# A change to a kernel

A Trainium2 kernel in raw Bass. Each change is traced through the code before it is run; then its result is given, and at the end why.

## The inputs

From the reference program:

~~~python
kernel_name = 'mk_early_fusion_d1_tok_img1024_r4_4797b3'
~~~

The reference program's inputs, by name, type and shape:

~~~text
x: float32 [16, 3, 96, 96]
txt: float32 [16, 128, 256]
L0_tok_W_lin: float32 [256, 768]
L0_tok_b_lin: float32 [256]
L0_tok_class_token: float32 [1, 1, 256]
L0_tok_position_embeddings: float32 [1, 37, 256]
L0_attn_Wq: float32 [256, 256]
L0_attn_Wk: float32 [256, 64]
L0_attn_Wv: float32 [256, 64]
L0_attn_Wo: float32 [256, 256]
L0_ffn_w1: float32 [1024, 256]
L0_ffn_conv_w: float32 [1024, 1, 3]
L0_ffn_conv_b: float32 [1024]
L0_ffn_w2: float32 [256, 1024]
~~~

## The kernel

This version passes the check below. Parts that the changes do not touch are left out, as marked.

~~~python
import numpy as np
from contextlib import ExitStack
import concourse.bass as bass
from concourse import mybir
F32 = mybir.dt.float32
BF16 = mybir.dt.bfloat16
F32R = mybir.dt.float32r
U16 = mybir.dt.uint16
I8 = mybir.dt.int8
ALU = mybir.AluOpType
ACT = mybir.ActivationFunctionType
AX = mybir.AxisListType
B = 16
CH, IMG, PATCH = 3, 96, 16
# ... lines 15 to 17 left out
SEQ = 1 + NPATCH + TXT
D = 256
HQ, HKV, HD = 16, 4, 16
REP = HQ // HKV
HALF_WINDOW = 32
HID = 1024
LN_EPS = 1e-5
QMAX = 127.0
CLIP_MIN = 1e-5
MAGIC = 12582912.0
NEG = -1e30
PAIRS = B // 2
T = 2 * SEQ
NT = 3
TT = T // NT
KD = D // 128
MH = HID // 128
QB = 30
NB = T // QB
QP = REP * QB
KW = QB + 2 * HALF_WINDOW
# ... lines 39 to 41 left out
VS = 2 * HD
QK = HKV * HD
# ... lines 44 to 50 stand in the diff
NPIX = B * GRID * IMG
FIRST_B = 4
FIRST_PIX = FIRST_B * GRID * IMG
FIRST_HALF = 128 * PATCH + HALFP
NTOK = B * NPATCH
TOKT = -(-NTOK // 128)
LAST_TOK = NTOK - 128 * (TOKT - 1)
# ... lines 58 to 60 left out
def tok_pieces(s):
    out = []
    for b in range(B):
        lo, hi = max(NPATCH * b, 128 * s), min(NPATCH * (b + 1), 128 * (s + 1))
        if lo < hi:
            t, row = ((0, 1), (1, SEQ - TT + 1))[b % 2]
            out.append((lo - 128 * s, hi - lo, b // 2, t, row + lo - NPATCH * b))
    return out
def tok_tiles(n):
    return [s for s in range(TOKT) if any(p[2] == n for p in tok_pieces(s))]
C_ID = 0
C_REST = 128
C_ROPE = C_REST
C_KVM = C_ROPE + NT * 2 * HD
C_MAGIC = C_KVM + HKV
C_HOT = C_MAGIC + 1
C_END = C_HOT + 128 + NPATCH
V_PARTS = [(j, t) for j in range(NB) for t in range(NT)
# ... lines 79 to 84 stand in the diff
TURN_K = (-7, -3)
SCORES = tuple(Q * j for j in range(NB))
SHIFT = tuple(Q * j + 4 for j in range(NB))
TURN_P = tuple(Q * j + 6 for j in range(NB))
CONTEXT = tuple(Q * j + 8 for j in range(NB))
CTX_END = [CONTEXT[js[-1]] for js in GROUPS]
TURN_CTX = tuple(q + 3 for q in CTX_END)
SELECT = tuple(q + 7 for q in CTX_END)
# ... lines 93 to 101 stand in the diff
KEEP_K = (-6, -2)
EXP = tuple(Q * j + 4 for j in range(NB))
# ... lines 104 to 114 stand in the diff
ADD_ATT = tuple(q + 12 for q in CTX_END)
VAR2 = (61,)
# ... lines 117 to 139 stand in the diff
    c = np.zeros((128, C_END), np.float32)
    c[:, C_ID:C_ID + 128] = np.eye(128, dtype=np.float32)
    for kv in range(HKV):
        for part in range(2):
            c[QK * part + HD * kv:QK * part + HD * (kv + 1), C_KVM + kv] = 1.0
    c[:, C_MAGIC] = MAGIC
    at = np.arange(C_END - C_HOT)
    c[at % NPATCH, C_HOT + at] = 1.0
# ... lines 148 to 165 left out
def build(nc, x, txt, w_lin, b_lin, cls, pos, wq, wk, wv, wo, w1, conv_w, conv_b, w2, consts, maskbits, out):
    with ExitStack() as ctx:
        def sb(name, shape, dt=F32):
            return ctx.enter_context(nc.sbuf_tensor(name, shape, dt))
        def sem(name):
            return ctx.enter_context(nc.semaphore(name))
        def sems(name, n):
            return [sem(f"{name}{k}") for k in range(n)]
        def carve(region, offset, rows, shape, dt=F32):
            size = int(np.prod(shape))
            cols = {F32: size, BF16: size // 2, I8: size // 4}[dt]
            view = region[0:rows, offset:offset + cols]
            if dt != F32:
                view = view.bitcast(dt)
            names = "abcd"[:len(shape)]
            if len(shape) > 1:
                view = view.rearrange(f"p ({' '.join(names)}) -> p {' '.join(names)}", **dict(zip(names, shape)))
            return view, offset + cols
        cst = sb("cst", [128, C_END])
        ident = cst[:, C_ID:C_ID + 128]
        rope_tab = cst[0:TT, C_ROPE:C_KVM].rearrange("p (t s h) -> p t s h", t=NT, s=2)
        kvmask = cst[:, C_KVM:C_KVM + HKV]
        magic = cst[:, C_MAGIC:C_MAGIC + 1]
# ... lines 189 to 192 left out
        ones = sb("ones", [128, 128])
        half_neg = sb("half_neg", [TT, NT])
        wqk = sb("wqk", [128, KD, QKC + QK])
        wo_sb = sb("wo_sb", [128, 2, D])
        cw = sb("cw", [128, MH, 3])
        cb = sb("cb", [128, MH])
        w1T = sb("w1T", [128, KD, HID])
        w2T = sb("w2T", [128, MH, D], BF16)
        w1s = sb("w1s", [128, 1])
        w2s = sb("w2s", [128, 1])
        wabs = sb("wabs", [128, 2])
        wstat = sb("wstat", [128, 8])
# ... lines 205 to 212 stand in the diff
        diag, at = carve(shared, at, TT, [T])
        w1n = sb("w1n", [128, MH, D])
        w2n = sb("w2n", [128, 2, HID])
        lin = sb("lin", [128, MH * D])
        wlin, at = carve(lin, 0, 128, [2, CH * PATCH * PATCH])
        w1q, at = carve(lin, 0, 128, [MH, D], BF16)
        w2q, at = carve(lin, at, 128, [2, HID], BF16)
        wlT = sb("wlT", [KROWS, HALFP, D])
        posb = sb("posb", [POSR, D])
        clsb = sb("clsb", [1, 2, D])
        wq_in = sb("wq_in", [128, KD, QC])
        wv_in = sb("wv_in", [128, KD, QK])
        tokp = sb("tokp", [128, 2, D])
# ... lines 226 to 230 left out
        xn = sb("xn", [TT, NT, D])
        xnT = sb("xnT", [128, KD, T])
        qk = sb("qk", [TT, NT, QKC + QK])
# ... lines 234 to 236 left out
        qsp = sb("qsp", [TT, NT, ROW])
        q_hl = [sb(f"q_hl{i}", [128, T, REP]) for i in range(2)]
        kbd = [sb(f"kbd{i}", [128, 2, HKV, T]) for i in range(2)]
        vw = [sb(f"vw{i}", [KW, NB, VS, HKV]) for i in range(2)]
        mx = sb("mx", [QP, 4, HKV])
        pr = sb("pr", [QP, 3, HKV * KW])
# ... lines 243 to 251 left out
        am1 = sb("am1", [TT, 4, NT])
        xT_hi = sb("xT_hi", [128, KD, T])
        xT_lo = sb("xT_lo", [128, KD, T])
        am2 = sb("am2", [TT, 4, NT])
# ... lines 256 to 261 stand in the diff
        img_in, img_rest = sems("img_in", CH), sems("img_rest", CH)
        txt_first, txt_rest = sem("txt_first"), sem("txt_rest")
        tok_in = sems("tok_in", TOKT)
        cls_made, cls_moved = sem("cls_made"), sem("cls_moved")
        zeroed, v_ones = sem("zeroed"), sem("v_ones")
        identb_made, neg_made = sem("identb_made"), sem("neg_made")
        wl_turned, wl_kept, wl_kept2 = sem("wl_turned"), sem("wl_kept"), sem("wl_kept2")
        wq_ordered = sem("wq_ordered")
        tok_summed, tok_kept = sem("tok_summed"), sem("tok_kept")
        w_absed, w_sumall, w_ternary, w_turned, w_kept = (sem(s) for s in (
            "w_absed", "w_sumall", "w_ternary", "w_turned", "w_kept"))
        setup_chain = sem("setup_chain")
        stats1, aggr1, var1, rstd1, xn_made = (sem(s) for s in ("stats1", "aggr1", "var1", "rstd1", "xn_made"))
        xn_turned, xn_kept = sem("xn_turned"), sem("xn_kept")
        qk_done, qk_kept = sem("qk_done"), sem("qk_kept")
        rope_parts, roped, q_high, q_split = sems("rope_parts", NT), sems("roped", NT), sems("q_high", NT), sems("q_split", NT)
        q_turned, q_kept, k_turned, k_kept = sem("q_turned"), sem("q_kept"), sem("k_turned"), sem("k_kept")
        v_in = sems("v_in", 2)
        scored, maxed, shifted, exped = sem("scored"), sem("maxed"), sem("shifted"), sem("exped")
        p_turned, p_kept, ctx_done = sem("p_turned"), sem("p_kept"), sem("ctx_done")
        ctx_kept, ctx_turned, sums_inv, ctx_normed = (sem(s) for s in (
            "ctx_kept", "ctx_turned", "sums_inv", "ctx_normed"))
        ctx_picked, sel_kept, wo_done, h1_made = sem("ctx_picked"), sem("sel_kept"), sem("wo_done"), sem("h1_made")
        stats2, aggr2, var2, rstd2, xn2_made = (sem(s) for s in ("stats2", "aggr2", "var2", "rstd2", "xn2_made"))
        max1, clip1, scale1, undo1, x_rounded, xs_made = (sem(s) for s in (
            "max1", "clip1", "scale1", "undo1", "x_rounded", "xs_made"))
# ... lines 288 to 295 stand in the diff
        out_v = out.rearrange("(n b) s d -> n (b s) d", b=2).rearrange("n (t p) d -> n p t d", t=NT)
        txt_v = txt.rearrange("(n b) s d -> b s n d", b=2)
# ... lines 298 to 310 left out
        def wait_inputs(eng, n):
# ... lines 312 to 314 left out
            eng.wait_ge(cls_made, 1)
            eng.wait_ge(cls_moved, 16)
            for s in tok_tiles(n):
                eng.wait_ge(tok_in[s], 16 * len(tok_pieces(s)))
        block = ctx.enter_context(nc.Block())
        @block.sync
        def _(sp):
# ... lines 322 to 372 left out
            sp.wait_ge(stored, 16 * PAIRS)
        @block.gpsimd
        def _(pool):
# ... lines 376 to 381 left out
            nc.gpsimd.memset(ones[:, :], 1.0).then_inc(v_ones, 1)
# ... lines 383 to 386 left out
            def norm1(n):
# ... lines 388 to 391 left out
                for t in range(NT):
                    o = nc.gpsimd.tensor_scalar(xn[:, t, :], h[:, n, t, :], mv1[:, t, 0:1], rs1[:, t:t + 1],
                                                ALU.subtract, ALU.mult)
                o.then_inc(xn_made, 1)
            def rope(n, t):
                heads = HQ + HKV
# ... lines 398 to 405 stand in the diff
                nc.gpsimd.tensor_tensor(rsn[:, :].rearrange("p (h d) -> p h d", h=heads), q_v,
                                        rope_tab[:, t, 1, :].unsqueeze(1).to_broadcast([TT, heads, HD]),
                                        ALU.mult).then_inc(rope_parts[t], 1)
                pool.wait_ge(rope_parts[t], n + 1)
                for e in range(2):
                    o = nc.gpsimd.tensor_tensor(qkr[:, e::2], rc[:, e::2], rsn[:, 1 - e::2], ALU.add)
                o.then_inc(roped[t], 1)
                pool.wait_ge(roped[t], n + 1)
                if n:
                    pool.wait_ge(q_turned if t < NT - 1 else k_turned, NT * n if t < NT - 1 else 2 * n)
                    if t < NT - 1:
                        pool.wait_ge(k_turned, 2 * n)
                r_v = qkr[:, :].rearrange("p (g c) -> p g c", c=QK)
                s_v = qsp[:, t, 0:2 * QKC].rearrange("p (g a c) -> p g a c", a=2, c=QK)
                nc.gpsimd.tensor_scalar(s_v[:, :, 0, :].bitcast(F32R), r_v, 1.0, 1.0, ALU.mult, ALU.mult)
                nc.gpsimd.tensor_scalar(qsp[:, t, 2 * QKC:].bitcast(F32R), qkr[:, QC:], 1.0, 1.0,
                                        ALU.mult, ALU.mult).then_inc(q_high[t], 1)
                pool.wait_ge(q_high[t], n + 1)
                nc.gpsimd.tensor_tensor(s_v[:, :, 1, :].bitcast(F32R), r_v, s_v[:, :, 0, :],
                                        ALU.subtract).then_inc(q_split[t], 1)
            def norm2(n):
# ... lines 427 to 429 left out
                pool.wait_ge(rstd2, n + 1)
                for t in range(NT):
# ... lines 432 to 453 stand in the diff
            lin_v = w_lin.rearrange("(t p) f -> t p f", p=128)
            for t in range(2):
                act.dma_start(wlin[:, t, :], lin_v[t]).then_inc(wlin_in, 16)
            act.dma_start(clsb[:, 0, :], cls[0, :, :]).then_inc(cls_in, 16)
            act.dma_start(clsb[:, 1, :], pos[0, 0:1, :]).then_inc(cls_in, 16)
            act.dma_start(posb[0:NPATCH, :], pos[0, 1:, :]).then_inc(pos_in, 16)
            act.dma_start(posb[NPATCH:POSR, :], b_lin.unsqueeze(0)).then_inc(pos_in, 16)
# ... lines 461 to 464 left out
            act.dma_start(wqk[:, :, QC:QKC], wk.rearrange("(k p) n -> p k n", p=128)).then_inc(wqk_in, 16)
            act.dma_start(wv_in[:, :, :], wv.rearrange("(k p) n -> p k n", p=128)).then_inc(wqk_in, 16)
            act.dma_start(mask_sb[:, :], maskbits).then_inc(mask_in, 16)
            wo_v = wo.rearrange("(v c e h) d -> e c v h d", v=HKV, c=2, e=2)
            for e in range(2):
                for c in range(2):
                    for kv in range(HKV):
                        r0 = QK * e + HD * kv
                        act.dma_start(wo_sb[r0:r0 + HD, c, :], wo_v[e, c, kv]).then_inc(wts_in, 16)
            for s in range(2):
# ... lines 475 to 510 stand in the diff
                g = NB * n + j
                act.wait_ge(shifted, g + 1)
                if g >= 3:
                    act.wait_ge(p_turned, g - 2)
                nc.scalar.activation(pr[:, g % 3, :], S_BANKS[g % 2][0:QP, 0:HKV * KW], ACT.Exp,
                                     scale=HD ** -0.5).then_inc(exped, 1)
            def keep_p(n, j):
# ... lines 518 to 521 left out
                nc.scalar.copy(pT[:, g % 3, :], PT_BANK[0:KW, 0:HKV * QP]).then_inc(p_kept, 1)
            def keep_ctx(n, k):
# ... lines 524 to 527 left out
                nc.scalar.copy(ctxT[:, 0:len(js) * QP], C_BANK[:, 0:len(js) * QP]).then_inc(ctx_kept, 1)
            def keep_sel(n, k):
                js = GROUPS[k]
                act.wait_ge(ctx_picked, NG * n + k + 1)
                if n and k == 0:
# ... lines 533 to 544 stand in the diff
                    act.wait_ge(up_done, MH * n)
                for k in range(KD):
                    o = nc.scalar.copy(xT_hi[:, k, :].bitcast(F32R), Z_BANKS[k][:, 0:T])
                o.then_inc(x_high, 1)
# ... lines 549 to 568 stand in the diff
                if s < 2:
                    nc.scalar.copy(w1T[:, s, :].bitcast(F32R), src).then_inc(w_kept, 1)
                else:
                    nc.scalar.copy(w2T[:, :, (s - 2) * 128:(s - 1) * 128],
                                   src.rearrange("p (m d) -> p m d", m=MH)).then_inc(w_kept, 1)
            for q in range(FIRST, LAST):
# ... lines 575 to 586 left out
                for n, _ in due(q, HIGH_X):
                    high_x(n)
                for n, m in due(q, MID):
                    mid(n, m)
# ... lines 591 to 606 stand in the diff
            def link(o):
                link_count[0] += 1
                o.then_inc(setup_chain, 1)
                dve.wait_ge(setup_chain, link_count[0])
            dve.wait_ge(ident_in, 16)
# ... lines 612 to 648 stand in the diff
                    dve.wait_ge(xn_made, n)
                for t in range(NT):
# ... lines 651 to 653 left out
                for t in range(NT):
                    o = nc.vector.bn_aggr(mv1[:, t, :], st1[:, t, :])
# ... lines 656 to 661 stand in the diff
                if g >= 4:
                    dve.wait_ge(shifted, g - 3)
                nc.vector.tensor_reduce(mx[:, g % 4, :].bitcast(F32R),
                                        S_BANKS[g % 2][0:QP, 0:HKV * KW].rearrange("p (k c) -> p k c", k=HKV),
                                        axis=AX.X, op=ALU.max).then_inc(maxed, 1)
            def norm(n, k):
# ... lines 668 to 670 left out
                nc.vector.reciprocal(rcp[:, 0:cnt * HKV], src[:, :, HD]).then_inc(sums_inv, 1)
                dve.wait_ge(sums_inv, NG * n + k + 1)
                nc.vector.tensor_tensor(ctxn[:, 0:cnt, :].rearrange("p c (v d) -> p (c v) d", d=HD), src[:, :, 0:HD],
                                        rcp[:, 0:cnt * HKV].unsqueeze(2).to_broadcast([QP, cnt * HKV, HD]),
                                        ALU.mult).then_inc(ctx_normed, 1)
            def add_att(n, t):
                dve.wait_ge(wo_done, NT * n + t + 1)
                nc.vector.tensor_tensor(h[:, n, t, :], N_BANK[0:TT, 0:D], h[:, n, t, :], ALU.add).then_inc(h1_made, 1)
                dve.wait_ge(h1_made, NT * n + t + 1)
                nc.vector.bn_stats(st2[:, t, :], h[:, n, t, :]).then_inc(stats2, 1)
            def var_2(n):
# ... lines 682 to 688 left out
                nc.vector.tensor_scalar(ve2[:, :], mv2[:, :, 1], LN_EPS, None, ALU.add).then_inc(var2, 1)
            def max_x(n):
                dve.wait_ge(xn2_made, n + 1)
                if n:
                    dve.wait_ge(x_rounded, n)
                    dve.wait_ge(xs_made, n)
                nc.vector.tensor_reduce(am1[:, 0, :], xn2[:, :, :], axis=AX.X, op=ALU.max,
                                        apply_absolute_value=True).then_inc(max1, 1)
                dve.wait_ge(max1, n + 1)
                nc.vector.tensor_scalar(am1[:, 1, :], am1[:, 0, :], CLIP_MIN, 1.0 / QMAX, ALU.max, ALU.mult).then_inc(clip1, 1)
                dve.wait_ge(clip1, n + 1)
                nc.vector.reciprocal(am1[:, 2, :], am1[:, 1, :]).then_inc(scale1, 1)
                nc.vector.tensor_scalar(am1[:, 3, :], am1[:, 1, :], w1s[0:TT, 0:1], None, ALU.mult).then_inc(undo1, 1)
            def low_x(n):
                dve.wait_ge(x_high, n + 1)
                if n:
                    dve.wait_ge(up_done, MH * n)
                for k in range(KD):
                    o = nc.vector.tensor_tensor(xT_lo[:, k, :].bitcast(F32R), Z_BANKS[k][:, 0:T], xT_hi[:, k, :],
                                                ALU.subtract)
                o.then_inc(x_low, 1)
            def taps(n, m):
                z_v = Z_BANKS[m % 2][:, 0:T].rearrange("p (b s) -> p b s", b=2)
                u_v = u[:, m, :].rearrange("p (b s) -> p b s", b=2)
                dve.wait_ge(mid_tap, MH * n + m + 1)
                nc.vector.scalar_tensor_tensor(out=u_v[:, :, 1:SEQ], in0=z_v[:, :, 0:S1], scalar=cw[:, m, 0:1],
                                               in1=u_v[:, :, 1:SEQ], op0=ALU.mult, op1=ALU.add).then_inc(left_tap, 1)
# ... lines 716 to 734 stand in the diff
                    dve.wait_ge(ffn_added, NT * n)
                nc.vector.tensor_reduce(am2[:, 0, :], Z_BANKS[0][0:TT, 0:NT * 128].rearrange("p (t c) -> p t c", t=NT),
                                        axis=AX.X, op=ALU.max).then_inc(max2, 1)
                dve.wait_ge(max2, n + 1)
                nc.vector.tensor_scalar(am2[:, 1, :], am2[:, 0, :], 2 * CLIP_MIN, 1.0 / QMAX, ALU.max, ALU.mult).then_inc(clip2, 1)
                dve.wait_ge(clip2, n + 1)
                nc.vector.reciprocal(am2[:, 2, :], am2[:, 1, :]).then_inc(scale2, 1)
                nc.vector.tensor_scalar(am2[:, 3, :], am2[:, 1, :], w2s[0:TT, 0:1], None, ALU.mult).then_inc(undo2, 1)
                dve.wait_ge(scale2, n + 1)
                if n:
                    dve.wait_ge(scale_spread, n)
                for t in range(NT):
# ... lines 747 to 759 stand in the diff
                if t == 0:
                    dve.wait_ge(undo2, n + 1)
                nc.vector.scalar_tensor_tensor(out=h[:, n, t, :], in0=Z_BANKS[t % 2][0:TT, 0:D], scalar=am2[:, 3, t:t + 1],
                                               in1=h[:, n, t, :], op0=ALU.mult, op1=ALU.add).then_inc(ffn_added, 1)
            for q in range(FIRST, LAST):
# ... lines 765 to 767 left out
                    norm(n, k)
                for n, t in due(q, ADD_ATT):
# ... lines 770 to 775 stand in the diff
                    max_x(n)
                for n, _ in due(q, LOW_X):
# ... lines 778 to 800 stand in the diff
            pe.wait_ge(wlin_in, 32)
            for s in range(4):
                dt, px0 = s // 2, 4 * (s % 2)
                for n in range(4):
                    o = nc.tensor.transpose(WL_BANKS[s][0:KROWS, n * 128:(n + 1) * 128], wlin[:, dt, px0 + n::HALFP], ident)
                o.then_inc(wl_turned, 1)
            def patch(s):
# ... lines 808 to 815 stand in the diff
                    nc.tensor.matmul(dst, img[:, at:at + PATCH * (rows - 1) + 1:PATCH], wlT[:, px, :],
                                     start=(px == 0), stop=False)
                shift = C_HOT + 128 * s % NPATCH
                nc.tensor.matmul(dst, cst[0:POSR, shift:shift + rows], posb[:, :],
                                 start=False, stop=True).then_inc(tok_summed, 1)
# ... lines 821 to 826 left out
            patch(0)
# ... lines 828 to 841 stand in the diff
                    o = nc.tensor.transpose(dst[:, m * 128:(m + 1) * 128], src, identb[:, :])
                o.then_inc(w_turned, 1)
            def turn_xn(n, k):
                if k == 0:
# ... lines 846 to 884 stand in the diff
                if j == 0:
                    pe.wait_ge(k_kept, 2 * (n + 1))
# ... lines 887 to 951 left out
            def turn_xs(n):
# ... lines 953 to 955 left out
                else:
                    pe.wait_ge(w_kept, 4)
                    pe.wait_ge(tok_kept, TOKT)
# ... lines 959 to 963 left out
            def up(n, m):
                if m < 2:
                    pe.wait_ge(x_low, n + 1)
                else:
                    pe.wait_ge(conv_done, MH * n + m - 1)
                dst = Z_BANKS[m % 2][:, 0:T]
# ... lines 970 to 973 left out
                o.then_inc(up_done, 1)
# ... lines 975 to 987 stand in the diff
                    o = nc.tensor.matmul(Z_BANKS[t % 2][0:TT, 0:D], gq[:, m, t * TT:(t + 1) * TT], w2T[:, m, :],
                                         start=(m == 0), stop=(m == MH - 1))
                o.then_inc(down_done, 1)
# ... lines 991 to 1052 left out
~~~

## The check

Each version is built for the chip and then run in the instruction-level simulator with its race detector on. The run must end, and the outputs must be finite and agree with the reference within bounds. A version can fail by a data race, a semaphore race, a deadlock, NaN or inf, wrong values, a read of memory that it has not written, or a refusal by the build. The simulator fills memory that was never written with NaN and refuses most reads of bytes that still belong to an earlier tile. The race detector takes semaphore waits and drains, with what follows from them, as order. Queue order serves between TensorE's matmuls and transposes, except in the row-tile case below; on another engine it does not order a compute instruction's write after an earlier compute instruction's read, whatever the distance. It also counts as data races, when nothing orders them, two engines on one PSUM bank and 32-partition quadrant, reads included; two matmuls from different row tiles of one tiling mode into one bank and quadrant; and two Pool instructions in which different Q7 cores both read or both write the same 16 partitions, the cores being counted from each operand's start partition. A wait on an engine's compute instruction covers its earlier compute instructions. Most reads of SBUF or PSUM bytes last written under another tensor's name are refused, padding included.

## Change 1, to the kernel above

~~~diff
--- before.py
+++ after.py
@@ -44,7 +44,6 @@
 QC = REP * QK
 QKC = QC + QK
 ROW = 2 * QKC + QK
-HALFC = MH // 2
 S1 = SEQ - 1
 KROWS = 2 * CH * PATCH
 HALFP = PATCH // 2
@@ -79,6 +78,7 @@
            if key_start(j) < TT * (t + 1) and key_start(j) + KW > TT * t]
 Q = 4
 STEP = Q * NB
+NP = MH // 2
 TURN_XN = (-43, -41)
 PROJECT = (-39, -35, -31)
 TURN_Q = (-27, -19, -11)
@@ -93,9 +93,9 @@
 OUT_PROJ = tuple(q + 11 for q in CTX_END)
 TURN_XS = (74,)
 UP = tuple(80 + 2 * m for m in range(MH))
-TURN_MAX = (104,)
-SPREAD = (106,)
-DOWN = (112, 114, 116)
+TURN_MAX = (107,)
+SPREAD = (109,)
+DOWN = (114, 116, 117)
 KEEP_XN = (-42, -40)
 KEEP_QK = (-38, -34, -30)
 KEEP_Q = (-26, -18, -10)
@@ -104,11 +104,9 @@
 KEEP_P = tuple(Q * j + 6 for j in range(NB))
 KEEP_CTX = tuple(q + 1 for q in CTX_END)
 KEEP_SEL = tuple(q + 8 for q in CTX_END)
-QUANT_X = (68,)
 HIGH_X = (75,)
 MID = tuple(81 + 2 * m for m in range(MH))
-TANH = (90, 97)
-CONV_G = (109, 110)
+TANH = tuple(86 + 4 * p for p in range(NP))
 STATS1 = (-52,)
 MAX_S = tuple(Q * j + 1 for j in range(NB))
 NORM = tuple(q + 4 for q in CTX_END)
@@ -117,23 +115,25 @@
 MAX_X = (66,)
 LOW_X = (76,)
 TAPS = tuple(82 + 2 * m for m in range(MH))
-SILU = (92, 98)
-SCALE2 = (105,)
-QUANT_G = (107, 108)
-ADD_FFN = (113, 115, 117)
+SILU = tuple(88 + 4 * p for p in range(NP))
+MAX_G = tuple(90 + 4 * p for p in range(NP))
+SCALE2 = (108,)
+QUANT_G = (110, 111, 112, 113)
+ADD_FFN = (115, 117, 118)
 NORM1 = (-47,)
 ROPE = (-37, -30, -22)
 NORM2 = (62,)
-DEQUANT_X = (69,)
+QUANT_X = (69,)
+CONV_G = (111, 112, 113, 114)
 LOAD_V = (-33,)
-STORE = (118,)
+STORE = (119,)
 FIRST, LAST = -52, (PAIRS - 1) * STEP + 120
-PATCHES = (-30, 0, 12, 24)
-KEEP_PATCH = (-29, 1, 13, 25)
-ABS_W, TERNARY = (-26, -22), (-14, -6)
-SUM_W = -20
-TURN_W = (2, 14, 26, 34)
-KEEP_W = (3, 15, 27, 35)
+PATCHES = (-29, 3, 11, 19)
+KEEP_PATCH = tuple(q + 1 for q in PATCHES)
+ABS_W, SUM_W = (4, 8), 15
+TERNARY = (18, 22, 26, 30, 34, 38)
+TURN_W = (31, 33, 43, 45)
+KEEP_W = (33, 35, 45, 47)
 def due(q, times):
     return [(n, k) for n in range(PAIRS) for k, t in enumerate(times) if t + STEP * n == q]
 def constants():
@@ -205,8 +205,8 @@
         shared = sb("shared", [128, NPIX + HALFP])
         img = shared[0:KROWS, :]
         u, at = carve(shared, 0, 128, [MH, T])
-        th, at = carve(shared, at, 128, [HALFC, T])
-        gm, at = carve(shared, at, 128, [3, T])
+        th, at = carve(shared, at, 128, [2, 2, T])
+        gm, at = carve(shared, at, 128, [NP + 1, T])
         g8, at = carve(shared, at, 128, [MH, T], I8)
         gq, at = carve(shared, at, 128, [MH, T], BF16)
         xn2, at = carve(shared, at, TT, [NT, D])
@@ -256,6 +256,14 @@
         banks = [ctx.enter_context(nc.psum_tensor(f"bank{k}", [128, 512], F32)) for k in range(8)]
         S_BANKS, PT_BANK, C_BANK, N_BANK, F_BANK, Z_BANKS = banks[0:2], *banks[2:6], banks[6:8]
         WL_BANKS = [*S_BANKS, PT_BANK, C_BANK]
+        def xn_bank(n, k):
+            return F_BANK if n else (F_BANK, C_BANK)[k]
+        def qk_bank(n, t):
+            return F_BANK if n else (N_BANK, PT_BANK, S_BANKS[0])[t]
+        def q_bank(n, t):
+            return F_BANK if n else (S_BANKS[1], F_BANK, C_BANK)[t]
+        def k_bank(n, part):
+            return F_BANK if n else (N_BANK, PT_BANK)[part]
         ident_in, wlin_in, consts_in, pos_in, cls_in, wqk_in = (sem(s) for s in (
             "ident_in", "wlin_in", "consts_in", "pos_in", "cls_in", "wqk_in"))
         wts_in, w12_in, mask_in = sem("wts_in"), sem("w12_in"), sem("mask_in")
@@ -288,8 +296,8 @@
         xs_turned, x_high, x_low = sem("xs_turned"), sem("x_high"), sem("x_low")
         up_done, mid_tap, left_tap, conv_done, tanhed, silued = (sem(s) for s in (
             "up_done", "mid_tap", "left_tap", "conv_done", "tanhed", "silued"))
-        half_maxed, g_maxed, max_turned, max2, clip2, scale2, undo2, diag_made = (sem(s) for s in (
-            "half_maxed", "g_maxed", "max_turned", "max2", "clip2", "scale2", "undo2", "diag_made"))
+        piece_maxed, g_maxed, max_turned, max2, clip2, scale2, undo2, diag_made = (sem(s) for s in (
+            "piece_maxed", "g_maxed", "max_turned", "max2", "clip2", "scale2", "undo2", "diag_made"))
         scale_spread, g_scaled, g_kept, down_done, ffn_added = (sem(s) for s in (
             "scale_spread", "g_scaled", "g_kept", "down_done", "ffn_added"))
         stored = sem("stored")
@@ -398,8 +406,10 @@
                 pool.wait_ge(qk_kept, NT * n + t + 1)
                 if t:
                     pool.wait_ge(q_split[t - 1], n + 1)
+                elif n > 1:
+                    pool.wait_ge(q_split[NT - 1], n)
                 elif n:
-                    pool.wait_ge(q_split[NT - 1], n)
+                    pool.wait_ge(q_split[0], 1)
                 q_v = qk[:, t, 0:QKC].rearrange("p (h d) -> p h d", h=heads)
                 nc.gpsimd.tensor_tensor(rc[:, :].rearrange("p (h d) -> p h d", h=heads), q_v,
                                         rope_tab[:, t, 0, :].unsqueeze(1).to_broadcast([TT, heads, HD]), ALU.mult)
@@ -432,22 +442,36 @@
                     o = nc.gpsimd.tensor_scalar(xn2[:, t, :], h[:, n, t, :], mv2[:, t, 0:1], rs2[:, t:t + 1],
                                                 ALU.subtract, ALU.mult)
                 o.then_inc(xn2_made, 1)
-            def dequant_x(n):
+            def quant_x(n):
+                pool.wait_ge(scale1, n + 1)
+                for t in range(NT):
+                    o = nc.gpsimd.tensor_scalar(xn2[:, t, :], xn2[:, t, :], am1[:, 2, t:t + 1], MAGIC,
+                                                ALU.mult, ALU.add)
+                o.then_inc(x_rounded, 1)
+                pool.wait_ge(undo1, n + 1)
                 pool.wait_ge(x_rounded, n + 1)
-                pool.wait_ge(undo1, n + 1)
                 for t in range(NT):
                     o = nc.gpsimd.tensor_scalar(xn2[:, t, :], xn2[:, t, :], MAGIC, am1[:, 3, t:t + 1],
                                                 ALU.subtract, ALU.mult)
                 o.then_inc(xs_made, 1)
+            def conv_g(n, p):
+                ms = slice(2 * p, 2 * p + 2)
+                pool.wait_ge(g_scaled, NP * n + p + 1)
+                if n:
+                    pool.wait_ge(down_done, NT * n)
+                nc.gpsimd.tensor_copy(gq[:, ms, :], g8[:, ms, :]).then_inc(g_kept, 1)
             for q in range(FIRST, LAST):
                 for n, _ in due(q, NORM1):
                     norm1(n)
                 for n, _ in due(q, NORM2):
                     norm2(n)
-                for n, _ in due(q, DEQUANT_X):
-                    dequant_x(n)
+                for n, _ in due(q, QUANT_X):
+                    quant_x(n)
+                for n, p in due(q, CONV_G):
+                    conv_g(n, p)
                 for n, t in due(q, ROPE):
-                    rope(n, t)
+                    if n or t == 0:
+                        rope(n, t)
         @block.scalar
         def _(act):
             act.dma_start(cst[:, 0:C_REST], consts[:, 0:C_REST]).then_inc(ident_in, 16)
@@ -475,36 +499,43 @@
                 act.wait_ge(wl_turned, 2 * s + 1)
                 nc.scalar.copy(wlT[:, 4 * 0:4, s * 128:(s + 1) * 128],
                                WL_BANKS[2 * s][0:KROWS, :].rearrange("p (x d) -> p x d", x=4)).then_inc(wl_kept, 1)
+            def keep_patch(s):
+                rows = 128 if s < TOKT - 1 else LAST_TOK
+                act.wait_ge(tok_summed, s + 1)
+                if s >= 2:
+                    act.wait_ge(tok_in[s - 2], 16 * len(tok_pieces(s - 2)))
+                nc.scalar.copy(tokp[0:rows, s % 2, :], Z_BANKS[s % 2][0:rows, 0:D]).then_inc(tok_kept, 1)
             act.wait_ge(wqk_in, 16 * 3)
             for k in range(KD):
                 nc.scalar.copy(wqk[:, k, 0:QC].rearrange("p (r v h) -> p v r h", r=REP, v=HKV),
                                wq_in[:, k, :].rearrange("p (v r h) -> p v r h", r=REP, v=HKV))
             nc.scalar.copy(wqk[:, :, QKC:].rearrange("p k (h v) -> p k h v", v=HKV),
                            wv_in[:, :, :].rearrange("p k (v h) -> p k h v", v=HKV)).then_inc(wq_ordered, 1)
+            keep_patch(0)
             act.wait_ge(consts_in, 16)
             def keep_xn(n, k):
                 act.wait_ge(xn_turned, KD * n + k + 1)
                 if n:
                     act.wait_ge(qk_done, NT * n)
-                nc.scalar.copy(xnT[:, k, :], F_BANK[:, 0:T]).then_inc(xn_kept, 1)
+                nc.scalar.copy(xnT[:, k, :], xn_bank(n, k)[:, 0:T]).then_inc(xn_kept, 1)
             def keep_qk(n, t):
                 act.wait_ge(qk_done, NT * n + t + 1)
                 if n:
                     act.wait_ge(rope_parts[t], n)
                     act.wait_ge(v_in[(n - 1) % 2], 16 * len(V_PARTS) * ((n - 1) // 2 + 1))
-                nc.scalar.copy(qk[:, t, :], F_BANK[0:TT, 0:QKC + QK]).then_inc(qk_kept, 1)
+                nc.scalar.copy(qk[:, t, :], qk_bank(n, t)[0:TT, 0:QKC + QK]).then_inc(qk_kept, 1)
             def keep_q(n, t):
                 act.wait_ge(q_turned, NT * n + t + 1)
                 if n >= 2:
                     act.wait_ge(scored, NB * (n - 1))
                 nc.scalar.copy(q_hl[n % 2][:, t * TT:(t + 1) * TT, :].bitcast(F32R),
-                               F_BANK[:, 0:REP * TT].rearrange("p (r c) -> p c r", r=REP)).then_inc(q_kept, 1)
+                               q_bank(n, t)[:, 0:REP * TT].rearrange("p (r c) -> p c r", r=REP)).then_inc(q_kept, 1)
             def keep_k(n, part):
                 act.wait_ge(k_turned, 2 * n + part + 1)
                 if n >= 2:
                     act.wait_ge(scored, NB * (n - 1))
                 for kv in range(HKV):
-                    o = nc.scalar.activation(kbd[n % 2][:, part, kv, :].bitcast(F32R), F_BANK[:, 0:T], ACT.Copy,
+                    o = nc.scalar.activation(kbd[n % 2][:, part, kv, :].bitcast(F32R), k_bank(n, part)[:, 0:T], ACT.Copy,
                                              scale=kvmask[:, kv:kv + 1])
                 o.then_inc(k_kept, 1)
             def exp(n, j):
@@ -533,12 +564,6 @@
                     act.wait_ge(wo_done, NT * n)
                 nc.scalar.copy(ctxP[:, :, js[0] * QB:(js[-1] + 1) * QB],
                                N_BANK[:, 0:len(js) * QP // 2].rearrange("p (q c) -> p c q", c=2)).then_inc(sel_kept, 1)
-            def quant_x(n):
-                act.wait_ge(scale1, n + 1)
-                for t in range(NT):
-                    o = nc.scalar.activation(xn2[:, t, :], xn2[:, t, :], ACT.Identity, bias=magic[0:TT, :],
-                                             scale=am1[:, 2, t:t + 1])
-                o.then_inc(x_rounded, 1)
             def high_x(n):
                 act.wait_ge(xs_turned, n + 1)
                 if n:
@@ -549,20 +574,15 @@
             def mid(n, m):
                 act.wait_ge(up_done, MH * n + m + 1)
                 if n:
-                    act.wait_ge(g_scaled, 2 * (n - 1) + m // HALFC + 1)
+                    act.wait_ge(g_scaled, NP * (n - 1) + m // 2 + 1)
                 nc.scalar.activation(u[:, m, :], Z_BANKS[m % 2][:, 0:T], ACT.Identity, bias=cb[:, m:m + 1],
                                      scale=cw[:, m, 1:2]).then_inc(mid_tap, 1)
-            def tanh(n, c):
-                act.wait_ge(conv_done, MH * n + HALFC * (c + 1))
-                if n or c:
-                    act.wait_ge(silued, 2 * n + c)
-                nc.scalar.activation(th[:, :, :], u[:, HALFC * c:HALFC * (c + 1), :], ACT.Tanh,
+            def tanh(n, p):
+                act.wait_ge(conv_done, MH * n + 2 * p + 2)
+                if n or p >= 2:
+                    act.wait_ge(silued, NP * n + p - 1)
+                nc.scalar.activation(th[:, p % 2, :, :], u[:, 2 * p:2 * p + 2, :], ACT.Tanh,
                                      scale=0.5).then_inc(tanhed, 1)
-            def conv_g(n, c):
-                act.wait_ge(g_scaled, 2 * n + c + 1)
-                if n:
-                    act.wait_ge(down_done, NT * n)
-                nc.scalar.copy(gq[:, HALFC * c:HALFC * (c + 1), :], g8[:, HALFC * c:HALFC * (c + 1), :]).then_inc(g_kept, 1)
             def keep_ternary(s):
                 act.wait_ge(w_turned, s + 1)
                 src = Z_BANKS[s % 2][:, :].bitcast(BF16)
@@ -591,16 +611,16 @@
                 for n, j in due(q, KEEP_P):
                     keep_p(n, j)
                 for n, part in due(q, KEEP_K):
-                    keep_k(n, part)
-                for n, _ in due(q, QUANT_X):
-                    quant_x(n)
-                for n, c in due(q, TANH):
-                    tanh(n, c)
-                for n, c in due(q, CONV_G):
-                    conv_g(n, c)
+                    if n or part == 0:
+                        keep_k(n, part)
+                for n, p in due(q, TANH):
+                    tanh(n, p)
                 for s, t in enumerate(KEEP_W):
                     if t == q:
                         keep_ternary(s)
+                for s, t in enumerate(KEEP_PATCH):
+                    if t == q:
+                        keep_patch(s + 1)
         @block.vector
         def _(dve):
             link_count = [0]
@@ -612,37 +632,33 @@
             nc.vector.tensor_copy(identb[:, :], ident).then_inc(identb_made, 1)
             nc.vector.tensor_scalar(neg_id[:, :].bitcast(F32R), ident[0:QP, 0:QP], -1.0, None,
                                     ALU.mult).then_inc(neg_made, 1)
-            dve.wait_ge(cls_in, 32)
-            nc.vector.tensor_tensor(h[0:1, :, 0, :], clsb[:, 0:1, :].to_broadcast([1, PAIRS, D]),
-                                    clsb[:, 1:2, :].to_broadcast([1, PAIRS, D]), ALU.add).then_inc(cls_made, 1)
             for s in range(2):
                 dve.wait_ge(wl_turned, 2 * s + 2)
                 nc.vector.tensor_copy(wlT[:, 4:8, s * 128:(s + 1) * 128],
                                       WL_BANKS[2 * s + 1][0:KROWS, :].rearrange("p (x d) -> p x d", x=4)).then_inc(wl_kept2, 1)
-            def keep_patch(s):
-                rows = 128 if s < TOKT - 1 else LAST_TOK
-                dve.wait_ge(tok_summed, s + 1)
-                if s >= 2:
-                    dve.wait_ge(tok_in[s - 2], 16 * len(tok_pieces(s - 2)))
-                nc.vector.tensor_copy(tokp[0:rows, s % 2, :], Z_BANKS[s % 2][0:rows, 0:D]).then_inc(tok_kept, 1)
-            keep_patch(0)
+            dve.wait_ge(cls_in, 32)
+            nc.vector.tensor_tensor(h[0:1, :, 0, :], clsb[:, 0:1, :].to_broadcast([1, PAIRS, D]),
+                                    clsb[:, 1:2, :].to_broadcast([1, PAIRS, D]), ALU.add).then_inc(cls_made, 1)
             def abs_w(n):
                 dve.wait_ge(w12_in, 32)
                 w = (w1n, w2n)[n]
                 nc.vector.tensor_reduce(wabs[:, n:n + 1], w[:, :, :], axis=AX.XY, op=ALU.add,
                                         apply_absolute_value=True).then_inc(w_absed, 1)
-            def ternary(n):
-                if n == 0:
+            def ternary(n, part):
+                w, tern = ((w1n, w1q), (w2n, w2q))[n]
+                if n == 0 and part == 0:
                     dve.wait_ge(w_sumall, 1)
-                    link(nc.vector.tensor_scalar(wstat[:, 0:2], PT_BANK[:, 0:2], 1.0 / (HID * D), CLIP_MIN,
+                    link(nc.vector.tensor_scalar(wstat[:, 0:2], Z_BANKS[1][:, 0:2], 1.0 / (HID * D), CLIP_MIN,
                                                  ALU.mult, ALU.max))
                     nc.vector.tensor_scalar(w1s[:, :], wstat[:, 0:1], 1.0, None, ALU.mult)
                     nc.vector.tensor_scalar(w2s[:, :], wstat[:, 1:2], 0.5, None, ALU.mult)
                     link(nc.vector.reciprocal(wstat[:, 2:4], wstat[:, 0:2]))
-                w, tern = ((w1n, w1q), (w2n, w2q))[n]
-                link(nc.vector.tensor_scalar(w[:, :, :], w[:, :, :], wstat[:, 2 + n:3 + n], MAGIC, ALU.mult, ALU.add))
-                link(nc.vector.tensor_scalar(w[:, :, :], w[:, :, :], MAGIC, 1.0, ALU.subtract, ALU.min))
-                nc.vector.tensor_scalar(tern[:, :, :], w[:, :, :], -1.0, None, ALU.max).then_inc(w_ternary, 1)
+                if part == 0:
+                    link(nc.vector.tensor_scalar(w[:, :, :], w[:, :, :], wstat[:, 2 + n:3 + n], MAGIC, ALU.mult, ALU.add))
+                elif part == 1:
+                    link(nc.vector.tensor_scalar(w[:, :, :], w[:, :, :], MAGIC, 1.0, ALU.subtract, ALU.min))
+                else:
+                    nc.vector.tensor_scalar(tern[:, :, :], w[:, :, :], -1.0, None, ALU.max).then_inc(w_ternary, 1)
             def stats1_of(n):
                 wait_inputs(dve, n)
                 if n:
@@ -656,6 +672,36 @@
                 o.then_inc(aggr1, 1)
                 dve.wait_ge(aggr1, n + 1)
                 nc.vector.tensor_scalar(ve1[:, :], mv1[:, :, 1], LN_EPS, None, ALU.add).then_inc(var1, 1)
+            def rope_first(t):
+                heads = HQ + HKV
+                rot, swap, both = pr[0:TT, 0, 0:QKC], pr[0:TT, 1, 0:QKC], pr[0:TT, 2, 0:QKC]
+                dve.wait_ge(qk_kept, t + 1)
+                if t == 2:
+                    dve.wait_ge(q_split[1], 1)
+                q_v = qk[:, t, 0:QKC].rearrange("p (h d) -> p h d", h=heads)
+                nc.vector.tensor_tensor(rot.rearrange("p (h d) -> p h d", h=heads), q_v,
+                                        rope_tab[:, t, 0, :].unsqueeze(1).to_broadcast([TT, heads, HD]), ALU.mult)
+                nc.vector.tensor_tensor(swap.rearrange("p (h d) -> p h d", h=heads), q_v,
+                                        rope_tab[:, t, 1, :].unsqueeze(1).to_broadcast([TT, heads, HD]),
+                                        ALU.mult).then_inc(rope_parts[t], 1)
+                dve.wait_ge(rope_parts[t], 1)
+                for e in range(2):
+                    o = nc.vector.tensor_tensor(both[:, e::2], rot[:, e::2], swap[:, 1 - e::2], ALU.add)
+                o.then_inc(roped[t], 1)
+                dve.wait_ge(roped[t], 1)
+                r_v = both.rearrange("p (g c) -> p g c", c=QK)
+                s_v = qsp[:, t, 0:2 * QKC].rearrange("p (g a c) -> p g a c", a=2, c=QK)
+                nc.vector.tensor_copy(s_v[:, :, 0, :].bitcast(F32R), r_v)
+                nc.vector.tensor_copy(qsp[:, t, 2 * QKC:].bitcast(F32R), both[:, QC:]).then_inc(q_high[t], 1)
+                dve.wait_ge(q_high[t], 1)
+                nc.vector.tensor_tensor(s_v[:, :, 1, :].bitcast(F32R), r_v, s_v[:, :, 0, :],
+                                        ALU.subtract).then_inc(q_split[t], 1)
+            def keep_k_first():
+                dve.wait_ge(k_turned, 2)
+                for kv in range(HKV):
+                    o = nc.vector.tensor_scalar(kbd[0][:, 1, kv, :].bitcast(F32R), k_bank(0, 1)[:, 0:T],
+                                                kvmask[:, kv:kv + 1], None, ALU.mult)
+                o.then_inc(k_kept, 1)
             def max_s(n, j):
                 g = NB * n + j
                 dve.wait_ge(scored, g + 1)
@@ -716,19 +762,21 @@
                 dve.wait_ge(left_tap, MH * n + m + 1)
                 nc.vector.scalar_tensor_tensor(out=u_v[:, :, 0:S1], in0=z_v[:, :, 1:SEQ], scalar=cw[:, m, 2:3],
                                                in1=u_v[:, :, 0:S1], op0=ALU.mult, op1=ALU.add).then_inc(conv_done, 1)
-            def silu(n, c):
-                ms = slice(HALFC * c, HALFC * (c + 1))
-                dve.wait_ge(tanhed, 2 * n + c + 1)
-                nc.vector.scalar_tensor_tensor(out=u[:, ms, :], in0=th[:, :, :], scalar=1.0, in1=u[:, ms, :],
+            def silu(n, p):
+                ms = slice(2 * p, 2 * p + 2)
+                dve.wait_ge(tanhed, NP * n + p + 1)
+                nc.vector.scalar_tensor_tensor(out=u[:, ms, :], in0=th[:, p % 2, :, :], scalar=1.0, in1=u[:, ms, :],
                                                op0=ALU.add, op1=ALU.mult).then_inc(silued, 1)
-                dve.wait_ge(silued, 2 * n + c + 1)
-                if n and c == 0:
+            def max_g(n, p):
+                dve.wait_ge(silued, NP * n + p + 1)
+                if n and p == 0:
                     dve.wait_ge(max_turned, n)
-                nc.vector.tensor_reduce(gm[:, c, :], u[:, ms, :].rearrange("p m t -> p t m"), axis=AX.X, op=ALU.max,
-                                        apply_absolute_value=True).then_inc(half_maxed, 1)
-                if c:
-                    dve.wait_ge(half_maxed, 2 * n + 2)
-                    nc.vector.tensor_tensor(gm[:, 2, :], gm[:, 0, :], gm[:, 1, :], ALU.max).then_inc(g_maxed, 1)
+                nc.vector.tensor_reduce(gm[:, p, :], u[:, 2 * p:2 * p + 2, :].rearrange("p m t -> p t m"), axis=AX.X,
+                                        op=ALU.max, apply_absolute_value=True).then_inc(piece_maxed, 1)
+                if p == NP - 1:
+                    dve.wait_ge(piece_maxed, NP * (n + 1))
+                    nc.vector.tensor_reduce(gm[:, NP, :], gm[:, 0:NP, :].rearrange("p m t -> p t m"), axis=AX.X,
+                                            op=ALU.max).then_inc(g_maxed, 1)
             def scale_2(n):
                 dve.wait_ge(max_turned, n + 1)
                 if n:
@@ -747,13 +795,13 @@
                     o = nc.vector.tensor_scalar(diag[:, t * TT:(t + 1) * TT], ident[0:TT, 0:TT], am2[:, 2, t:t + 1],
                                                 None, ALU.mult)
                 o.then_inc(diag_made, 1)
-            def quant_g(n, c):
-                ms = slice(HALFC * c, HALFC * (c + 1))
+            def quant_g(n, p):
+                ms = slice(2 * p, 2 * p + 2)
                 dve.wait_ge(scale_spread, n + 1)
                 if n:
-                    dve.wait_ge(g_kept, 2 * (n - 1) + c + 1)
+                    dve.wait_ge(g_kept, NP * (n - 1) + p + 1)
                 nc.vector.tensor_tensor(g8[:, ms, :], u[:, ms, :],
-                                        Z_BANKS[1][:, 0:T].unsqueeze(1).to_broadcast([128, HALFC, T]),
+                                        Z_BANKS[1][:, 0:T].unsqueeze(1).to_broadcast([128, 2, T]),
                                         ALU.mult).then_inc(g_scaled, 1)
             def add_ffn(n, t):
                 dve.wait_ge(down_done, NT * n + t + 1)
@@ -770,6 +818,12 @@
                     add_att(n, t)
                 for n, _ in due(q, STATS1):
                     stats1_of(n)
+                for n, t in due(q, ROPE):
+                    if n == 0 and t:
+                        rope_first(t)
+                for n, part in due(q, KEEP_K):
+                    if n == 0 and part:
+                        keep_k_first()
                 for n, _ in due(q, VAR2):
                     var_2(n)
                 for n, _ in due(q, MAX_X):
@@ -778,23 +832,22 @@
                     low_x(n)
                 for n, m in due(q, TAPS):
                     taps(n, m)
-                for n, c in due(q, SILU):
-                    silu(n, c)
+                for n, p in due(q, SILU):
+                    silu(n, p)
+                for n, p in due(q, MAX_G):
+                    max_g(n, p)
                 for n, _ in due(q, SCALE2):
                     scale_2(n)
-                for n, c in due(q, QUANT_G):
-                    quant_g(n, c)
+                for n, p in due(q, QUANT_G):
+                    quant_g(n, p)
                 for n, t in due(q, ADD_FFN):
                     add_ffn(n, t)
-                for s, t in enumerate(KEEP_PATCH):
-                    if t == q:
-                        keep_patch(s + 1)
                 for n, t in enumerate(ABS_W):
                     if t == q:
                         abs_w(n)
-                for n, t in enumerate(TERNARY):
+                for s, t in enumerate(TERNARY):
                     if t == q:
-                        ternary(n)
+                        ternary(s // 3, s % 3)
         @block.tensor
         def _(pe):
             pe.wait_ge(ident_in, 16)
@@ -808,8 +861,6 @@
                 rows = 128 if s < TOKT - 1 else LAST_TOK
                 if s >= 2:
                     pe.wait_ge(tok_kept, s - 1)
-                if s == TOKT - 1:
-                    pe.wait_ge(w_kept, 1)
                 dst = Z_BANKS[s % 2][0:rows, 0:D]
                 for px in range(HALFP):
                     at = HALFP + px + s * 128 * PATCH
@@ -828,14 +879,15 @@
             pe.wait_ge(wq_ordered, 1)
             def sum_weights():
                 pe.wait_ge(w_absed, 2)
+                pe.wait_ge(tok_kept, TOKT - 1)
                 pe.wait_ge(v_ones, 1)
-                nc.tensor.matmul(PT_BANK[:, 0:2], ones[:, :], wabs[:, :], start=True, stop=True).then_inc(w_sumall, 1)
+                nc.tensor.matmul(Z_BANKS[1][:, 0:2], ones[:, :], wabs[:, :], start=True, stop=True).then_inc(w_sumall, 1)
             def turn_ternary(s):
                 pe.wait_ge(identb_made, 1)
                 pe.wait_ge(w_ternary, 1 if s < 2 else 2)
                 if s >= 2:
                     pe.wait_ge(w_kept, s - 1)
-                pe.wait_ge(tok_kept, min(TOKT, s + 3))
+                pe.wait_ge(tok_kept, TOKT)
                 dst = Z_BANKS[s % 2][:, :].bitcast(BF16)
                 for m in range(MH):
                     src = w1q[:, m, s * 128:(s + 1) * 128] if s < 2 else w2q[:, s - 2, m * 128:(m + 1) * 128]
@@ -846,39 +898,42 @@
                     pe.wait_ge(xn_made, n + 1)
                     if n:
                         pe.wait_ge(k_kept, 2 * n)
-                else:
+                elif n:
                     pe.wait_ge(xn_kept, KD * n + k)
                 for t in range(NT):
-                    o = nc.tensor.transpose(F_BANK[:, t * TT:(t + 1) * TT], xn[:, t, k * 128:(k + 1) * 128],
+                    o = nc.tensor.transpose(xn_bank(n, k)[:, t * TT:(t + 1) * TT], xn[:, t, k * 128:(k + 1) * 128],
                                             ident[0:TT, 0:TT])
                 o.then_inc(xn_turned, 1)
             def project(n, t):
                 if t == 0:
                     pe.wait_ge(xn_kept, KD * (n + 1))
-                else:
+                elif n:
                     pe.wait_ge(qk_kept, NT * n + t)
                 for k in range(KD):
-                    o = nc.tensor.matmul(F_BANK[0:TT, 0:QKC + QK], xnT[:, k, t * TT:(t + 1) * TT], wqk[:, k, :],
+                    o = nc.tensor.matmul(qk_bank(n, t)[0:TT, 0:QKC + QK], xnT[:, k, t * TT:(t + 1) * TT], wqk[:, k, :],
                                          start=(k == 0), stop=(k == KD - 1))
                 o.then_inc(qk_done, 1)
             def turn_q(n, t):
                 pe.wait_ge(q_split[t], n + 1)
                 if t == 0:
                     pe.wait_ge(qk_kept, NT * (n + 1))
-                else:
+                elif n:
                     pe.wait_ge(q_kept, NT * n + t)
                 for r in range(REP):
-                    o = nc.tensor.transpose(F_BANK[:, r * TT:(r + 1) * TT], qsp[:, t, 2 * QK * r:2 * QK * (r + 1)],
+                    o = nc.tensor.transpose(q_bank(n, t)[:, r * TT:(r + 1) * TT], qsp[:, t, 2 * QK * r:2 * QK * (r + 1)],
                                             ident[0:TT, 0:TT])
                 o.then_inc(q_turned, 1)
             def turn_k(n, part):
-                if part == 0:
+                if n == 0:
+                    for t in range(NT):
+                        pe.wait_ge(q_split[t], 1)
+                elif part == 0:
                     pe.wait_ge(q_kept, NT * (n + 1))
                 else:
                     pe.wait_ge(k_kept, 2 * n + part)
                 at = 2 * QC + QK * part
                 for t in range(NT):
-                    o = nc.tensor.transpose(F_BANK[:, t * TT:(t + 1) * TT], qsp[:, t, at:at + 2 * QK], ident[0:TT, 0:TT])
+                    o = nc.tensor.transpose(k_bank(n, part)[:, t * TT:(t + 1) * TT], qsp[:, t, at:at + 2 * QK], ident[0:TT, 0:TT])
                 o.then_inc(k_turned, 1)
             def scores(n, j):
                 g = NB * n + j
@@ -975,13 +1030,13 @@
             def turn_max(n):
                 pe.wait_ge(g_maxed, n + 1)
                 for t in range(NT):
-                    o = nc.tensor.transpose(Z_BANKS[0][0:TT, t * 128:(t + 1) * 128], gm[:, 2, t * TT:(t + 1) * TT], ident)
+                    o = nc.tensor.transpose(Z_BANKS[0][0:TT, t * 128:(t + 1) * 128], gm[:, NP, t * TT:(t + 1) * TT], ident)
                 o.then_inc(max_turned, 1)
             def spread(n):
                 pe.wait_ge(diag_made, n + 1)
                 nc.tensor.matmul(Z_BANKS[1][:, 0:T], ones[0:TT, :], diag, start=True, stop=True).then_inc(scale_spread, 1)
             def down(n, t):
-                pe.wait_ge(g_kept, 2 * (n + 1))
+                pe.wait_ge(g_kept, NP * (n + 1))
                 if t == 2:
                     pe.wait_ge(ffn_added, NT * n + 1)
                 for m in range(MH):
~~~

### Trace

1. Diff order.
   - `HALFC` goes and `NP = 4` comes. The schedule tuples, patch times and weight times move.
   - `th` becomes [2,2,T] and `gm` [NP+1,T], both in `shared`.
   - Pair 0 gets its own banks for xn, qk, q and k.
   - `half_maxed` becomes `piece_maxed`. `rope` has a new n=1 wait.
   - Pool takes `quant_x` (fused with dequant) and `conv_g`. ScalarE takes `keep_patch` (buffer `tokp`, semaphore `tok_kept`).
   - Tanh, silu, max and quant run in four pieces.
   - VectorE takes `rope_first` (scratch in `pr`) and `keep_k_first`. The cls add moves and `ternary` is split in three.
   - TensorE: `patch` loses a `w_kept` wait, `sum_weights` moves to Z_BANKS[1], `turn_ternary` waits for all of `tok_kept`, `turn_max` reads row NP of `gm`, and `down` changes its count.

2. Space. TT = T/3, and QB = 30 divides T. `REP * TT` columns must fit 512, so T ≤ 384. `shared` has 16·6·96+8 = 9224 columns. The printed carves are u 8T, th 4T, gm 5T, g8 2T, gq 4T, xn2 768 and diag T, or 24T+768. TXT is left out. T is even and a multiple of 30, so T ≤ 360 and the sum is at most 9408. At T = 330 it is 8688, and at 360 it would overflow. With SEQ = 37+TXT a multiple of 15, TXT is 128 for T = 330 and 143 for T = 360. The first is the natural size and fits, so NB = 11 and STEP = 44 below.

3. Pair 0 banks on the write side. Do early overwrites lose data?
   - xn goes to F and C. `project(0,0)` waits `xn_kept` 2, so both are read before `turn_q(0,1)` reuses F and `turn_q(0,2)` reuses C.
   - qk goes to N, PT and S0. `turn_q(0,0)` waits `qk_kept` 3, so `turn_k` may reuse N and PT, and `scores(0,0)` S0.
   - The WL banks were read into `wlT`. Every patch reads `wlT`, but the waits ahead of `patch(0)` (821 to 826) are left out.
   - q(0,0) in S1 and q(0,2) in C are read by ScalarE before `keep_k(0,0)`. `scores` at j == 0 waits `k_kept` 2, which needs both that and the VectorE increment. PT, N, C, S1 and F are all free from there.

4. Is `k_kept`, now raised by two engines, a semaphore race? Increments 1 and 2 are unordered, but the only waits they serve ask for 2. `turn_k` for n == 0 no longer waits on it. Increment 3 comes from `keep_k(1,0)`, after `k_turned` 3, and TensorE reaches that only after `turn_xn(1,0)` waited `k_kept` 2. No wait has two possible providers.

5. `rope_first`.
   - `pr` is [120,3,4·94=376] at QB = 30, and TT = 110 with QKC = 320 fits.
   - The rope table and `kvmask` need `consts_in`: ScalarE waits for it before `keep_xn`, and `qk_kept` and `k_turned` carry that on.
   - t=1: `qk_kept` 2, then `rope_parts[1]`, `roped[1]`, `q_high[1]` and `q_split[1]`, each waited before its dependent read.
   - t=2 waits `q_split[1]` before rewriting rot, swap and both.
   - `exp(0,0)` writes pr[:,0] after `shifted` 1, which depends on `maxed` 1 from VectorE, later than both ropes.
   - Groups: 320/64 = 5, s_v covers 640 columns, and the last 64 are written by the second copy, so `turn_k` at 512..704 reads only written bytes.

6. Shared rope semaphores. Pool's `rope(1,1)` raises `rope_parts[1]` to 2 after `qk_kept` 5. Before that, `keep_qk(1,1)` waited `rope_parts[1]` 1, and TensorE had `k_kept` 2, which follows all of VectorE's pair-0 ropes. Pool's rc and rsn were last used in `rope(0,0)`, so `q_split[0]` ≥ 1 is right for n = 1. For n = 2 the wait is `q_split[2]` ≥ 2, DVE's increment plus Pool's n=1 one. Closed.

7. `keep_k_first` writes kbd[0] part 1 from PT. The next writer is `keep_k(2,1)`, after `scored` NB. VectorE reads PSUM and a [128,1] SBUF scalar, which is legal: the Trainium skill's PSUM page allows one tensor input from PSUM and says pointer scalars do not count.

8. Patches and weights. TOKT = 5. Patches 2, 3 and 4 use Z0, Z1 and Z0 at q = 3, 11 and 19, each waiting `tok_kept` s-1.
   - `sum_weights` at 15 takes Z1 and waits `tok_kept` 4, raised by ScalarE at 12 before any need of `patch(4)`. No cycle.
   - `ternary` part 0 at 18 reads Z1. `turn_ternary(1)` at 33 rewrites it after `w_ternary` 1 (q 26).
   - w1q and w2q overwrite `wlin` after `w_sumall`, which follows TensorE's transposes.
   - `turn_ternary(2)` needs `w_ternary` 2 (q 38) and `w_kept` 1 (q 33).
   - The removed `w_kept` 1 wait in the last patch belonged to the old order; all turns now follow `tok_kept` 5.
   - `w1s` and `w2s` come before a linked reciprocal.

9. Image alias. Pool's `norm2(0)` writes xn2 over img. `rstd2` needs all three `wo_done`, and the last OUT_PROJ is 8+40+11 = 59, behind `patch(4)` at 19. u, th and gm come later.

10. FFN pieces.
   - `tanh` p=0 needs `conv_done` 2 (q 84), p=3 needs 8 (q 96, run at 98). Slot p%2 waits `silued` 4n+p-1: p=2, n=0 gives 1; p=0, n=1 gives 3, the piece that last used slot 0; p=1 gives 4.
   - `max_g` waits its `silued`, and the final reduce waits `piece_maxed` 4(n+1). gm[:,0] is rewritten after `max_turned` n.
   - `mid(n,m)` waits `g_scaled` 4(n-1)+m//2+1: for n=1, m=7 that is 4.

11. Pool work.
   - `quant_x` waits `scale1`, which follows `max_x`'s read and `xn2_made`. The in-place second pass waits `x_rounded` and `undo1`. am1 is rewritten after `xs_made` n.
   - `conv_g` waits `g_scaled` 4n+p+1, and `down_done` 3n before rewriting gq. g8 is rewritten after `g_kept`. Operands are SBUF, starting at partition 0, so each Q7 core keeps its partitions.
   - Cycle test near q = 110: VectorE runs `max_x(n+1)` before `quant_g(n,0)`. It needs `norm2(n+1)`, Pool at 106, ahead of `conv_g(n,0)` at 111. Pool at 113 needs `scale1` from 110. No loop.

12. Z banks at the end. `turn_max` follows `g_maxed` (all taps), `spread` follows `diag_made`, `down(0)` follows `g_kept` 4(n+1), which implies Z1 was read, and `down(2)` waits the first `ffn_added`. The next `turn_xs` at 118 has its n > 0 waits left out. The last STORE is 119+308 = 427, inside LAST = 428.

13. Values. `tensor_copy` into F32R replaces a multiply by 1.0. It should round on output, and a later F32R write rounds again. Quantising with a separately rounded product changes only ties.

14. Forecast: no unordered access or short count appears. The riskiest access is `rope_first`'s scratch in `pr`, closed by `maxed` → `shifted` before `exp`. Step 2 rests on T = 330. A pass is expected.

Verdict before the run: it passes the check (chance of passing: 83 in 100).

### Result

The version passed the check.

## Why change 1 passed

A near version failed with a data race:

~~~text
PsumBankConflict: PSUM bank conflict (core 0): Activation READ(bank2) and the earlier PE WRITE(bank2) both use PSUM bank 2, partitions 0-31, and nothing orders them: the earlier instruction is PE instruction #130 and engine Activation is only synchronized with PE instructions through #129.
Prior Instruction I-3854 :  PE Matmult wait:S[v_ones]>=1 out=[dt.float32@bank2_set:[[512, 128], [1, 2]]] in=[dt.float32@wabs_set:[[2, 128], [1, 2]], dt.float32@ones_set:[[128, 128], [1, 128]]] start_tensor_calc=True stop_tensor_calc=True tile_size=(128, 128) tile_position=(0, 0)  update:S[w_sumall]++1
[cut]
~~~

From that version to this one:

~~~diff
--- before.py
+++ after.py
@@ -649,5 +649,5 @@
                 if n == 0 and part == 0:
                     dve.wait_ge(w_sumall, 1)
-                    link(nc.vector.tensor_scalar(wstat[:, 0:2], PT_BANK[:, 0:2], 1.0 / (HID * D), CLIP_MIN,
+                    link(nc.vector.tensor_scalar(wstat[:, 0:2], Z_BANKS[1][:, 0:2], 1.0 / (HID * D), CLIP_MIN,
                                                  ALU.mult, ALU.max))
                     nc.vector.tensor_scalar(w1s[:, :], wstat[:, 0:1], 1.0, None, ALU.mult)
@@ -862,6 +862,4 @@
                 if s >= 2:
                     pe.wait_ge(tok_kept, s - 1)
-                if s == TOKT - 1:
-                    pe.wait_ge(w_kept, 1)
                 dst = Z_BANKS[s % 2][0:rows, 0:D]
                 for px in range(HALFP):
@@ -882,6 +880,7 @@
             def sum_weights():
                 pe.wait_ge(w_absed, 2)
+                pe.wait_ge(tok_kept, TOKT - 1)
                 pe.wait_ge(v_ones, 1)
-                nc.tensor.matmul(PT_BANK[:, 0:2], ones[:, :], wabs[:, :], start=True, stop=True).then_inc(w_sumall, 1)
+                nc.tensor.matmul(Z_BANKS[1][:, 0:2], ones[:, :], wabs[:, :], start=True, stop=True).then_inc(w_sumall, 1)
             def turn_ternary(s):
                 pe.wait_ge(identb_made, 1)
@@ -889,5 +888,5 @@
                 if s >= 2:
                     pe.wait_ge(w_kept, s - 1)
-                pe.wait_ge(tok_kept, min(TOKT, s + 3))
+                pe.wait_ge(tok_kept, TOKT)
                 dst = Z_BANKS[s % 2][:, :].bitcast(BF16)
                 for m in range(MH):
~~~

The weight sum is the place that could most easily have broken. The change moves `SUM_W` from -20 to 15, which is inside pair 0's attention. There `PT_BANK` is in use: `TURN_P` gives 6, 10, 14, 18.

In the near version, PE #130 writes bank 2 after waiting only for `w_absed` and `v_ones`. `banks[2]` is `PT_BANK`. Activation is synchronized only through #129. The reader is likely `keep_p(0, 2)`, due at 14 with its transpose; the message does not name it. Its `p_turned` wait covers the transpose but not the later sum. The sum could also overwrite two columns that are still to be copied.

The passing version writes `Z_BANKS[1][:, 0:2]` after `pe.wait_ge(tok_kept, TOKT - 1)`. That is 4, so ScalarE has read patches 1 and 3 out of that bank. Patch 4 uses `Z_BANKS[0]`. VectorE reads the sums after `w_sumall`. The next write there, `turn_ternary(1)`, waits for `w_ternary` 1, which follows that read.

The rule is in the check's text and the message. The Trainium skill's page "PSUM — Partial Sum Buffer" supports it: two engines on one bank and quadrant at once collide. In the kernel before the change, the time -20 put the sum ahead of all the score work.

On a chip. No chip run of this version is shown, and a pass in the simulator leaves that open.

The trace in hindsight. The forecast was right. Step 8 decided it: `Z_BANKS[1]`, `tok_kept` 4 and `w_ternary` 1 close the moved sum. Step 2 takes T = 330 because `TXT` is left out, though the printed `VAR2` at 61 agrees with NB = 11. Step 12 leaves the later `turn_xs` waits open, and step 13 guesses at rounding; the pass settles both for the simulator only. Step 14 names the `pr` scratch as riskiest, while the near version broke at the sum's bank. Step 8 gave the removed `w_kept` wait little weight: kept, `patch(4)` at 19 would wait for `keep_ternary(0)` at 33, which needs `turn_ternary(0)` at 31 behind it on TensorE. That is a deadlock the near version also carried (not run, since the bank conflict came first).

To carry over. When a change moves setup work in time, list who uses its PSUM bank at the new time, and check that its waits cover the other engines' reads. Check too that every wait kept from the old order is still met by work ahead of it.
